# LoRA embedding product widened from a 16-row to a 128-row contraction with zero padding

A Trainium2 kernel in raw Bass, reviewed for correctness before it was run.

## The reference

~~~python
import numpy as np
import jax
import jax.numpy as jnp
def _softmax(x, axis=-1):
    return jax.nn.softmax(x, axis=axis)
def _gelu(x):
    return jax.nn.gelu(x, approximate=True)
def _silu(x):
    return jax.nn.silu(x)
def _sigmoid(x):
    return jax.nn.sigmoid(x)
def _layernorm(x, axis=-1, eps=1e-05):
    m = jnp.mean(x, axis=axis, keepdims=True)
    v = jnp.var(x, axis=axis, keepdims=True)
    return (x - m) / jnp.sqrt(v + eps)
def _scatter_add(tgt, idx, src, axis=0):
    return tgt.at[idx].add(src)
def _segment_sum(src, seg, n):
    return jax.ops.segment_sum(src, seg, n)
kernel_name = 'mk_lm_tower_d1_tok_ids1024_r4_1e805e'
def setup_inputs(seed: int=0):
    np.random.seed(seed)
    _w = jnp.asarray
    def _rec_inputs():
        import jax
        import jax.numpy as jnp
        _rk = jax.random.key(seed)
        x = jax.random.randint(jax.random.fold_in(_rk, 1), (64, 128), 0, 12564, jnp.int32)
        return x
    x = _rec_inputs()
    def _L0_tok_setup():
        import jax, jax.numpy as jnp
        import numpy as np
        VOCAB, EMBED_DIM, R = (50257, 256, 16)
        ALPHA = 32
        BATCH, SEQ = (8, 1024)
        key = jax.random.key(seed)
        k1, k2, k3, k4 = jax.random.split(key, 4)
        x = jax.random.randint(k1, (BATCH, SEQ), 0, VOCAB, dtype=jnp.int64)
        W = jax.random.normal(k2, (VOCAB, EMBED_DIM), dtype=jnp.float32)
        A = jax.random.normal(k3, (VOCAB, R), dtype=jnp.float32) * 0.01
        B = jax.random.normal(k4, (R, EMBED_DIM), dtype=jnp.float32)
        return {'x': x, 'W': W, 'A': A, 'B': B}
    _L0_tok_all = _L0_tok_setup()
    _L0_tok_in = {k: v for k, v in _L0_tok_all.items() if k in ('W', 'A', 'B')}
    del _L0_tok_all
    def _L0_attn_setup():
        import jax, jax.numpy as jnp
        import numpy as np
        D_MODEL = 256
        NUM_HEADS = 16
        DK = D_MODEL // NUM_HEADS
        key = jax.random.key(seed)
        kx, kq, kk, kv, ko = jax.random.split(key, 5)
        B, S = (4, 512)
        bound = float(np.sqrt(6.0 / (D_MODEL + D_MODEL)))
        uni = lambda k: jax.random.uniform(k, (D_MODEL, D_MODEL), jnp.float32, -bound, bound)
        return {'x': jax.random.normal(kx, (B, S, D_MODEL), jnp.float32), 'q_heads': uni(kq), 'k_heads': uni(kk), 'v_heads': uni(kv), 'output_proj': uni(ko)}
    _L0_attn_all = _L0_attn_setup()
    _L0_attn_in = {k: v for k, v in _L0_attn_all.items() if k in ('q_heads', 'k_heads', 'v_heads', 'output_proj')}
    del _L0_attn_all
    def _L0_ffn_setup():
        import jax, jax.numpy as jnp
        import numpy as np
        E = 16
        G = 4
        EPG = E // G
        K = 4
        TOPK_GROUP = 2
        PER_GROUP_K = K // TOPK_GROUP
        def _route(xf, router_w, correction_bias):
            S = xf.shape[0]
            logits = xf @ router_w.T
            scores = jax.nn.sigmoid(logits)
            sb = scores + correction_bias
            grp_top = jax.lax.top_k(sb.reshape(S, G, EPG), PER_GROUP_K)[0]
            group_scores = grp_top.sum(axis=-1)
            _, group_idx = jax.lax.top_k(group_scores, TOPK_GROUP)
            group_mask = jnp.zeros((S, G), sb.dtype).at[jnp.arange(S)[:, None], group_idx].set(1.0)
            score_mask = jnp.broadcast_to(group_mask[:, :, None], (S, G, EPG)).reshape(S, E)
            masked = jnp.where(score_mask > 0, sb, -jnp.inf)
            _, topk_idx = jax.lax.top_k(masked, K)
            w = jnp.take_along_axis(scores, topk_idx, axis=1)
            w = w / (w.sum(axis=-1, keepdims=True) + 1e-20)
            return (topk_idx, w, scores)
        key = jax.random.key(seed)
        ks = jax.random.split(key, 9)
        B, T, C, H, HS = (2, 256, 256, 64, 512)
        std = 0.02
        return {'x': jax.random.normal(ks[0], (B, T, C), jnp.float32), 'router_w': jax.random.normal(ks[1], (E, C), jnp.float32) * std, 'correction_bias': jnp.zeros((E,), jnp.float32), 'gate_w': jax.random.normal(ks[2], (E, C, H), jnp.float32) * std, 'up_w': jax.random.normal(ks[3], (E, C, H), jnp.float32) * std, 'down_w': jax.random.normal(ks[4], (E, H, C), jnp.float32) * std, 'shared_gate_w': jax.random.normal(ks[5], (HS, C), jnp.float32) * std, 'shared_up_w': jax.random.normal(ks[6], (HS, C), jnp.float32) * std, 'shared_down_w': jax.random.normal(ks[7], (C, HS), jnp.float32) * std}
    _L0_ffn_all = _L0_ffn_setup()
    _L0_ffn_in = {k: v for k, v in _L0_ffn_all.items() if k in ('router_w', 'correction_bias', 'gate_w', 'up_w', 'down_w', 'shared_gate_w', 'shared_up_w', 'shared_down_w')}
    del _L0_ffn_all
    return {'x': x, 'L0_tok_W': _L0_tok_in['W'], 'L0_tok_A': _L0_tok_in['A'], 'L0_tok_B': _L0_tok_in['B'], 'L0_attn_q_heads': _L0_attn_in['q_heads'], 'L0_attn_k_heads': _L0_attn_in['k_heads'], 'L0_attn_v_heads': _L0_attn_in['v_heads'], 'L0_attn_output_proj': _L0_attn_in['output_proj'], 'L0_ffn_router_w': _L0_ffn_in['router_w'], 'L0_ffn_correction_bias': _L0_ffn_in['correction_bias'], 'L0_ffn_gate_w': _L0_ffn_in['gate_w'], 'L0_ffn_up_w': _L0_ffn_in['up_w'], 'L0_ffn_down_w': _L0_ffn_in['down_w'], 'L0_ffn_shared_gate_w': _L0_ffn_in['shared_gate_w'], 'L0_ffn_shared_up_w': _L0_ffn_in['shared_up_w'], 'L0_ffn_shared_down_w': _L0_ffn_in['shared_down_w']}
def reference(x, L0_tok_W, L0_tok_A, L0_tok_B, L0_attn_q_heads, L0_attn_k_heads, L0_attn_v_heads, L0_attn_output_proj, L0_ffn_router_w, L0_ffn_correction_bias, L0_ffn_gate_w, L0_ffn_up_w, L0_ffn_down_w, L0_ffn_shared_gate_w, L0_ffn_shared_up_w, L0_ffn_shared_down_w):
    import jax
    import jax.numpy as jnp
    def _L0_tok_ref(x, W, A, B):
        import jax, jax.numpy as jnp
        import numpy as np
        VOCAB, EMBED_DIM, R = (50257, 256, 16)
        ALPHA = 32
        BATCH, SEQ = (8, 1024)
        scale = ALPHA / R
        origin_out = W[x]
        lora_out = scale * (A[x] @ B)
        return origin_out + lora_out
    def _L0_attn_ref(x, q_heads, k_heads, v_heads, output_proj):
        import jax, jax.numpy as jnp
        import numpy as np
        D_MODEL = 256
        NUM_HEADS = 16
        DK = D_MODEL // NUM_HEADS
        B, S, _ = x.shape
        def proj(W):
            return (x @ W.T).reshape(B, S, NUM_HEADS, DK).transpose(0, 2, 1, 3)
        q, k, v = (proj(q_heads), proj(k_heads), proj(v_heads))
        scale = 1.0 / jnp.sqrt(jnp.asarray(DK, x.dtype))
        scores = jnp.einsum('bhqd,bhkd->bhqk', q, k) * scale
        causal = jnp.triu(jnp.ones((S, S), bool), k=1)
        scores = jnp.where(causal, jnp.asarray(-jnp.inf, scores.dtype), scores)
        attn = jax.nn.softmax(scores, axis=-1)
        out = jnp.einsum('bhqk,bhkd->bhqd', attn, v)
        out = out.transpose(0, 2, 1, 3).reshape(B, S, D_MODEL)
        return out @ output_proj.T
    def _L0_ffn_ref(x, router_w, correction_bias, gate_w, up_w, down_w, shared_gate_w, shared_up_w, shared_down_w):
        import jax, jax.numpy as jnp
        import numpy as np
        E = 16
        G = 4
        EPG = E // G
        K = 4
        TOPK_GROUP = 2
        PER_GROUP_K = K // TOPK_GROUP
        def _route(xf, router_w, correction_bias):
            S = xf.shape[0]
            logits = xf @ router_w.T
            scores = jax.nn.sigmoid(logits)
            sb = scores + correction_bias
            grp_top = jax.lax.top_k(sb.reshape(S, G, EPG), PER_GROUP_K)[0]
            group_scores = grp_top.sum(axis=-1)
            _, group_idx = jax.lax.top_k(group_scores, TOPK_GROUP)
            group_mask = jnp.zeros((S, G), sb.dtype).at[jnp.arange(S)[:, None], group_idx].set(1.0)
            score_mask = jnp.broadcast_to(group_mask[:, :, None], (S, G, EPG)).reshape(S, E)
            masked = jnp.where(score_mask > 0, sb, -jnp.inf)
            _, topk_idx = jax.lax.top_k(masked, K)
            w = jnp.take_along_axis(scores, topk_idx, axis=1)
            w = w / (w.sum(axis=-1, keepdims=True) + 1e-20)
            return (topk_idx, w, scores)
        B, T, C = x.shape
        S = B * T
        xf = x.reshape(S, C)
        sg = xf @ shared_gate_w.T
        su = xf @ shared_up_w.T
        shared_out = jax.nn.silu(sg) * su @ shared_down_w.T
        topk_idx, w, _scores = _route(xf, router_w, correction_bias)
        combine = jnp.zeros((S, E), xf.dtype).at[jnp.arange(S)[:, None], topk_idx].add(w)
        g = jnp.einsum('sc,ech->esh', xf, gate_w)
        u = jnp.einsum('sc,ech->esh', xf, up_w)
        h = jax.nn.silu(g) * u
        hw = h * combine.T[:, :, None]
        routed = jnp.einsum('esh,ehc->sc', hw, down_w)
        return (shared_out + routed).reshape(B, T, C)
    h = _L0_tok_ref(x, L0_tok_W, L0_tok_A, L0_tok_B)
    h = h + _L0_attn_ref(_layernorm(h, axis=-1), L0_attn_q_heads, L0_attn_k_heads, L0_attn_v_heads, L0_attn_output_proj)
    h = h + _L0_ffn_ref(_layernorm(h, axis=-1), L0_ffn_router_w, L0_ffn_correction_bias, L0_ffn_gate_w, L0_ffn_up_w, L0_ffn_down_w, L0_ffn_shared_gate_w, L0_ffn_shared_up_w, L0_ffn_shared_down_w)
    return h
_drawn_inputs = setup_inputs
def setup_inputs(seed=0):
    import zlib
    import numpy as np
    out = dict(_drawn_inputs(seed))
    spreads = {'L0_ffn_correction_bias': (0.0, 0.8)}
    factors = {'L0_ffn_router_w': 8.0,
     'L0_ffn_gate_w': 8.0,
     'L0_ffn_up_w': 8.0,
     'L0_ffn_down_w': 8.0,
     'L0_ffn_shared_gate_w': 8.0,
     'L0_ffn_shared_up_w': 8.0,
     'L0_ffn_shared_down_w': 8.0}
    for name, (base, spread) in spreads.items():
        noise = np.random.default_rng([zlib.crc32(name.encode()), seed]).standard_normal(out[name].shape)
        drawn = base * np.exp(spread * noise) if base else spread * noise
        out[name] = jnp.asarray(drawn.astype(out[name].dtype))
    for name, factor in factors.items():
        out[name] = (out[name] * factor).astype(out[name].dtype)
    return out
~~~

## The kernel before

This version passed the check below.

Parts that the change does not touch are left out, as marked.

~~~python
from contextlib import ExitStack
import numpy as np
import concourse.bass as bass
from concourse import mybir
ALU = mybir.AluOpType
ACT = mybir.ActivationFunctionType
AX_X = mybir.AxisListType.X
F32 = mybir.dt.float32
F32R = mybir.dt.float32r
I32 = mybir.dt.int32
P = 128
SEQS = 64
PAIRS = SEQS // 2
D = 256
KC = D // P
HEADS = 16
DK = D // HEADS
RANK = 16
LORA_SCALE = 2.0
EPS = 1e-5
E = 16
EG = 4
HID = 16 * 64 + 512
CH = HID // P
CH_ROUTED = 16 * 64 // P
CHUNKS = tuple(range(CH_ROUTED, CH)) + tuple(range(CH_ROUTED))
SHARED = CH - CH_ROUTED
GT = 4
GROUPS = SEQS // GT
TOK = GT * P
NEVER = 3.0e38
W_COLS = 3 * CH * D
PIECE = W_COLS // PAIRS
PASSES = ((0, 0), (0, 1), (1, 0))
def need(eng, sem, count):
    if not isinstance(count, int) or count > 0:
        eng.wait_ge(sem, count)
def need_before(eng, met, met_count, *counts):
    counts = [(sem, n if isinstance(n, int) else eng.compute_val(n)) for sem, n in counts]
    eng.wait_ge(met, met_count)
    for sem, n in counts:
        need(eng, sem, n)
def slot(g, c, e):
    return 4 * g + 2 * c + e
def build(nc, idx_d, emb_d, lora_a_d, lora_b_d, attn_w_d, ffn_w_d, router_d, bias_d, ident_d, const_d, sel_d, out_d):
    with ExitStack() as whole:
        def keep(name, shape, dt=F32):
            return whole.enter_context(nc.sbuf_tensor(name, shape, dt))
        h = keep("h", [P, SEQS, D])
        ffn_hi = keep("ffn_hi", [P, W_COLS], F32R)
        ffn_lo = keep("ffn_lo", [P, W_COLS], F32R)
        ident = keep("ident", [P, P])
        with ExitStack() as ctx:
            attention_block(nc, ctx, h, ffn_hi, ffn_lo, ident, idx_d, emb_d, lora_a_d, lora_b_d, attn_w_d, ffn_w_d,
                            ident_d, const_d)
        with ExitStack() as ctx:
            expert_block(nc, ctx, h, ffn_hi, ffn_lo, ident, router_d, bias_d, sel_d, out_d)
def attention_block(nc, ctx, h, ffn_hi, ffn_lo, ident, idx_d, emb_d, lora_a_d, lora_b_d, attn_w_d, ffn_w_d,
                    ident_d, const_d):
    def sb(name, shape, dt=F32):
        return ctx.enter_context(nc.sbuf_tensor(name, shape, dt))
    def bank(name):
        return ctx.enter_context(nc.psum_tensor(name, [P, 512], F32))
    def sem(name):
        return ctx.enter_context(nc.semaphore(name))
    mask = sb("mask", [P, P])
    parity = sb("parity", [P, 2])
    head_sel = sb("head_sel", [HEADS, KC, P])
    idx = sb("idx", [P, SEQS], I32)
    lora_b = sb("lora_b", [RANK, D])
    attn_w = sb("attn_w", [P, 2, 4, KC, D], F32R)
    piece = sb("piece", [P, PIECE])
    minus_half = sb("minus_half", [P, 2])
    idx_pair = sb("idx_pair", [P, 2], I32)
    emb_rows = sb("emb_rows", [P, 2, D])
    a_rows = sb("a_rows", [P, 2, P])
    a_T = sb("a_T", [RANK, 2 * P])
    stats = sb("stats", [P, 2, 6])
    mean_var = sb("mean_var", [P, 2, 2])
    var_eps = sb("var_eps", [P, 2])
    rstd = sb("rstd", [P, 2])
    xn = sb("xn", [P, 2, D])
    xT = sb("xT", [P, 2, KC, 2 * P], F32R)
    qT = sb("qT", [P, 2, KC, 2 * P], F32R)
    kT = sb("kT", [P, 2, KC, 2, 2 * P], F32R)
    v_wide = sb("v_wide", [P, 2, HEADS, 2 * DK])
    probs = sb("probs", [P, HEADS, P])
    neg_max = sb("neg_max", [P, HEADS])
    sums = sb("sums", [P, HEADS])
    recip = sb("recip", [P, P])
    recip_T = sb("recip_T", [HEADS, P])
    recip_rows = sb("recip_rows", [P, KC * P])
    probs_T = sb("probs_T", [P, HEADS, P])
    attn = sb("attn", [P, KC * P])
    attn_r = sb("attn_r", [P, 2, KC * P], F32R)
    scores_ps = [bank(f"scores_ps{g}") for g in range(4)]
    turn_ps = [bank(f"turn_ps{k}") for k in range(2)]
    attn_ps = bank("attn_ps")
    misc_ps = bank("misc_ps")
    const_in, b_in, w_in, idx_in = sem("const_in"), sem("b_in"), sem("w_in"), sem("idx_in")
    rows_in, piece_in = sem("rows_in"), sem("piece_in")
    zeros_set, b_scaled, w_hi, w_lo = sem("zeros_set"), sem("b_scaled"), sem("w_hi"), sem("w_lo")
    idx_copied, rstd_ready, piece_hi, piece_lo = sem("idx_copied"), sem("rstd_ready"), sem("piece_hi"), sem("piece_lo")
    scores_done, turned, recip_turned, attn_done = sem("scores_done"), sem("turned"), sem("recip_turned"), sem("attn_done")
    a_turned, lora_done, v_done, x_turned = sem("a_turned"), sem("lora_done"), sem("v_done"), sem("x_turned")
    q_done, k_done, out_done = sem("q_done"), sem("k_done"), sem("out_done")
    masked, turn_odd_out, recip_done, recip_T_out = sem("masked"), sem("turn_odd_out"), sem("recip_done"), sem("recip_T_out")
    recip_rows_out, attn_normed, attn_hi, attn_lo = sem("recip_rows_out"), sem("attn_normed"), sem("attn_hi"), sem("attn_lo")
    a_out, embedded, stats_done, mv_done = sem("a_out"), sem("embedded"), sem("stats_done"), sem("mv_done")
    eps_added, normed, x_lo, q_lo, k_lo, added = (sem("eps_added"), sem("normed"), sem("x_lo"), sem("q_lo"),
                                                  sem("k_lo"), sem("added"))
    exps, turn_even_out, v_out, x_hi, q_hi, k_hi = (sem("exps"), sem("turn_even_out"), sem("v_out"), sem("x_hi"),
                                                    sem("q_hi"), sem("k_hi"))
    block = ctx.enter_context(nc.Block())
    @block.sync
    def _(sp):
        sp.dma_start(idx[:], idx_d).then_inc(idx_in, 16)
        sp.dma_start(ident[:], ident_d).then_inc(const_in, 16)
        sp.dma_start(probs[:].rearrange("p a b -> p (a b)"), attn_w_d).then_inc(w_in, 16)
        sp.dma_start(lora_b[:], lora_b_d).then_inc(b_in, 16)
        sp.dma_start(mask[:], const_d[:, 0:P]).then_inc(const_in, 16)
        sp.dma_start(parity[:], const_d[:, P:P + 2]).then_inc(const_in, 16)
        sp.dma_start(head_sel[:], const_d[0:HEADS, P + 2:P + 2 + KC * P].rearrange("h (c m) -> h c m", c=KC)
                     ).then_inc(const_in, 16)
        sp.dma_start(piece[:], ffn_w_d[:, 0:PIECE]).then_inc(piece_in, 16)
        with sp.Fori(1, PAIRS) as i:
            sp.wait_ge(piece_lo, i)
            sp.dma_start(piece[:], ffn_w_d[:, bass.ds(i * PIECE, PIECE)]).then_inc(piece_in, 16)
    @block.gpsimd
    def _(pool):
        def gather(pair):
            need(pool, embedded, 2 * pair)
            nc.gpsimd.tensor_copy(idx_pair[:], idx[:, bass.ds(2 * pair, 2)]).then_inc(idx_copied, 1)
            need_before(pool, idx_in, 16, (idx_copied, pair + 1))
            for s in range(2):
                at = bass.IndirectOffsetOnAxis(ap=idx_pair[:, s:s + 1], axis=0)
                nc.gpsimd.indirect_dma_start(out=emb_rows[:, s, :], out_offset=None, in_=emb_d,
                                             in_offset=at).then_inc(rows_in, 16)
                nc.gpsimd.indirect_dma_start(out=a_rows[:, s, 0:RANK], out_offset=None, in_=lora_a_d,
                                             in_offset=at).then_inc(rows_in, 16)
        def root(pair):
            pool.wait_ge(eps_added, pair + 1)
            nc.gpsimd.tensor_tensor(rstd[:], var_eps[:], minus_half[:], ALU.pow).then_inc(rstd_ready, 1)
        def split_piece(i):
            at = bass.ds(i * PIECE, PIECE)
            pool.wait_ge(piece_in, 16 * (i + 1))
            nc.gpsimd.tensor_copy(ffn_hi[:, at], piece[:]).then_inc(piece_hi, 1)
            pool.wait_ge(piece_hi, i + 1)
            nc.gpsimd.tensor_tensor(ffn_lo[:, at], piece[:], ffn_hi[:, at].bitcast(F32),
                                    ALU.subtract).then_inc(piece_lo, 1)
        nc.gpsimd.memset(a_rows[:], 0.0).then_inc(zeros_set, 1)
        nc.gpsimd.memset(minus_half[:], -0.5).then_inc(zeros_set, 1)
        nc.gpsimd.memset(v_wide[:], 0.0).then_inc(zeros_set, 1)
        nc.gpsimd.memset(recip[:], 0.0).then_inc(zeros_set, 1)
        pool.wait_ge(zeros_set, 4)
        pool.wait_ge(idx_in, 16)
        gather(0)
        root(0)
        gather(1)
        root(1)
        gather(2)
        def body(i, roots=True, gathers=True):
            split_piece(i)
            if roots:
                root(i + 2)
            if gathers:
                gather(i + 3)
        body(0)
        with pool.Fori(1, PAIRS - 3) as i:
            body(i)
        body(PAIRS - 3, gathers=False)
        body(PAIRS - 2, roots=False, gathers=False)
        body(PAIRS - 1, roots=False, gathers=False)
    @block.tensor
    def _(pe):
        def turn_a(pair):
            pe.wait_ge(rows_in, 64 * (pair + 1))
            for s in range(2):
                mm = nc.tensor.transpose(attn_ps[:, D + s * P:D + (s + 1) * P], a_rows[:, s, :], ident[:])
            mm.then_inc(a_turned, 1)
        def lora(pair):
            pe.wait_ge(a_out, pair + 1)
            need(pe, turn_odd_out, 4 * (pair - 1))
            for s in range(2):
                mm = nc.tensor.matmul(turn_ps[1][:, s * D:(s + 1) * D], a_T[:, s * P:(s + 1) * P], lora_b[:],
                                      start=True, stop=True)
            mm.then_inc(lora_done, 1)
        def turn_x(pair):
            pe.wait_ge(normed, 2 * pair + 2)
            need(pe, v_out, pair)
            for s in range(2):
# ... lines 192 to 234 left out
        def turn_probs(n, g):
            pe.wait_ge(exps, 4 * n + g + 1)
            for j in range(4):
                mm = nc.tensor.transpose(turn_ps[g % 2][:, j * P:(j + 1) * P], probs[:, 4 * g + j, :], ident[:])
            mm.then_inc(turned, 1)
        def turn_recip(n):
            pe.wait_ge(recip_done, n + 1)
            need(pe, added, n)
            nc.tensor.transpose(attn_ps[:, D:D + P], recip[:], ident[:]).then_inc(recip_turned, 1)
        def attend(n, s):
            pe.wait_ge(recip_T_out, n + 1)
            pe.wait_ge(turn_even_out, 2 * n + 2)
            pe.wait_ge(turn_odd_out, 2 * n + 2)
            for c in range(KC):
                nc.tensor.matmul(attn_ps[:, D + c * P:D + (c + 1) * P], head_sel[:, c, :], recip_T[:],
                                 start=True, stop=True)
            for c in range(KC):
                for e in range(2):
                    for g in range(4):
                        mm = nc.tensor.matmul(attn_ps[32 * g:32 * g + 32, c * P:(c + 1) * P],
                                              v_wide[:, s, 8 * c + 2 * g + e, :], probs_T[:, slot(g, c, e), :],
                                              start=(e == 0), stop=(e == 1))
            mm.then_inc(attn_done, 1)
        def project_out(n):
            pe.wait_ge(attn_lo, n + 1)
            for c in range(KC):
                for t, (a, b) in enumerate(PASSES):
                    mm = nc.tensor.matmul(attn_ps[:, 0:D], attn_r[:, a, c * P:(c + 1) * P], attn_w[:, b, 3, c, :],
                                          start=(c == 0 and t == 0), stop=(c == KC - 1 and t == 2))
            mm.then_inc(out_done, 1)
        def qk_read(pair):
            pe.wait_ge(q_hi, pair + 1)
            pe.wait_ge(q_lo, pair + 1)
            pe.wait_ge(k_hi, pair + 1)
            pe.wait_ge(k_lo, pair + 1)
        pe.wait_ge(const_in, 64)
        pe.wait_ge(zeros_set, 4)
        turn_a(0)
        pe.wait_ge(b_scaled, 1)
        lora(0)
        turn_x(0)
        pe.wait_ge(a_out, 1)
        turn_a(1)
        pe.wait_ge(w_hi, 1)
        pe.wait_ge(w_lo, 1)
        project_k(0)
        project_q(0)
        pe.wait_ge(embedded, 2)
        lora(1)
        project_v(0)
        qk_read(0)
        scores(0, 0, 0)
        scores(0, 0, 1)
        def body(i, first=False, following=True, after=True):
            a, b, before = 2 * i, 2 * i + 1, 2 * i - 1
            need(pe, turn_even_out, 4 * i)
            turn_probs(a, 0)
            if following:
                pe.wait_ge(embedded, 2 * i + 4)
            else:
                pe.wait_ge(turn_odd_out, 4 * i)
            turn_probs(a, 1)
            scores(b, 1, 0)
            if not first:
                project_out(before)
            pe.wait_ge(turn_even_out, 2 * a + 1)
            turn_probs(a, 2)
            if following:
                turn_x(i + 1)
            pe.wait_ge(turn_odd_out, 2 * a + 1)
            turn_probs(a, 3)
            if first:
                pe.wait_ge(a_out, 2)
            turn_recip(a)
            if following:
# ... lines 310 to 335 left out
            if after:
                pe.wait_ge(a_out, i + 3)
            turn_recip(b)
            if following:
# ... lines 340 to 346 left out
        body(PAIRS - 2, after=False)
        body(PAIRS - 1, following=False, after=False)
        project_out(SEQS - 1)
    @block.vector
    def _(dve):
        def mask_scores(n, *groups):
            for g in groups:
                need_before(dve, w_lo, 1, (scores_done, 4 * n + g + 1), (turned, 4 * n - 3 + g))
                for j in range(4):
                    last = nc.vector.tensor_tensor_reduce(
                        probs[:, 4 * g + j, :], scores_ps[g][:, j * P:(j + 1) * P], mask[:], 1.0, NEVER,
                        ALU.add, ALU.min, neg_max[:, 4 * g + j:4 * g + j + 1])
                last.then_inc(masked, 1)
        def invert_sums(n):
            dve.wait_ge(exps, 4 * n + 4)
            need(dve, recip_turned, n)
            nc.vector.reciprocal(recip[:, 0:HEADS], sums[:]).then_inc(recip_done, 1)
        def turn_recip(n):
            dve.wait_ge(recip_turned, n + 1)
            need(dve, attn_done, n)
            nc.vector.tensor_copy(recip_T[:], attn_ps[0:HEADS, D:D + P]).then_inc(recip_T_out, 1)
        def norm_attention(n):
            dve.wait_ge(attn_done, n + 1)
            nc.vector.tensor_copy(recip_rows[:], attn_ps[:, D:2 * D]).then_inc(recip_rows_out, 1)
            dve.wait_ge(recip_rows_out, n + 1)
            nc.vector.tensor_tensor(attn[:], attn_ps[:, 0:D], recip_rows[:], ALU.mult).then_inc(attn_normed, 1)
            dve.wait_ge(attn_normed, n + 1)
            need(dve, out_done, n)
            nc.vector.tensor_copy(attn_r[:, 0, :], attn[:]).then_inc(attn_hi, 1)
            dve.wait_ge(attn_hi, n + 1)
            nc.vector.tensor_tensor(attn_r[:, 1, :], attn[:], attn_r[:, 0, :].bitcast(F32),
                                    ALU.subtract).then_inc(attn_lo, 1)
        def copy_a(pair, out_before):
            dve.wait_ge(a_turned, pair + 1)
            need(dve, out_done, out_before)
            need(dve, lora_done, pair)
            nc.vector.tensor_copy(a_T[:], attn_ps[0:RANK, D:D + 2 * P]).then_inc(a_out, 1)
        def embed(pair):
            dve.wait_ge(lora_done, pair + 1)
            dve.wait_ge(rows_in, 64 * (pair + 1))
            for s in range(2):
                n = 2 * pair + s
                nc.vector.tensor_tensor(h[:, n, :], turn_ps[1][:, s * D:(s + 1) * D], emb_rows[:, s, :],
                                        ALU.add).then_inc(embedded, 1)
            for s in range(2):
                n = 2 * pair + s
                need_before(dve, w_lo, 1, (embedded, n + 1))
                nc.vector.bn_stats(stats[:, s, :], h[:, n, :]).then_inc(stats_done, 1)
        def average(pair):
            for s in range(2):
                n = 2 * pair + s
                need_before(dve, w_lo, 1, (stats_done, n + 1))
                nc.vector.bn_aggr(mean_var[:, s, :], stats[:, s, :]).then_inc(mv_done, 1)
            dve.wait_ge(mv_done, 2 * pair + 2)
            need(dve, rstd_ready, pair)
            nc.vector.tensor_scalar(var_eps[:], mean_var[:, :, 1], EPS, None, ALU.add).then_inc(eps_added, 1)
        def norm(pair):
            dve.wait_ge(rstd_ready, pair + 1)
            need(dve, x_turned, pair)
            for s in range(2):
                n = 2 * pair + s
                nc.vector.tensor_scalar(xn[:, s, :], h[:, n, :], mean_var[:, s, 0:1], rstd[:, s:s + 1],
                                        ALU.subtract, ALU.mult).then_inc(normed, 1)
        def add_attention(n):
            dve.wait_ge(out_done, n + 1)
            nc.vector.tensor_tensor(h[:, n, :], attn_ps[:, 0:D], h[:, n, :], ALU.add).then_inc(added, 1)
        def copy_turned(n, g):
            dve.wait_ge(turned, 4 * n + g + 1)
            need(dve, attn_done, n)
            nc.vector.tensor_copy(probs_T[:, 4 * g:4 * g + 4, :],
                                  turn_ps[1][:].rearrange("p (j q) -> p j q", j=4)).then_inc(turn_odd_out, 1)
        def low_x(pair):
            dve.wait_ge(x_turned, pair + 1)
            dve.wait_ge(x_hi, pair + 1)
            need(dve, v_done, pair)
            nc.vector.tensor_tensor(xT[:, 1].rearrange("p k n -> p (k n)"), misc_ps[:],
                                    xT[:, 0].rearrange("p k n -> p (k n)").bitcast(F32),
                                    ALU.subtract).then_inc(x_lo, 1)
        def low_q(pair):
            need(dve, scores_done, 8 * pair)
            dve.wait_ge(q_hi, pair + 1)
            nc.vector.scalar_tensor_tensor(out=qT[:, 1], in0=turn_ps[0][:].rearrange("p (c n) -> p c n", c=KC),
                                           scalar=-DK ** -0.5, in1=qT[:, 0].bitcast(F32), op0=ALU.mult,
                                           op1=ALU.subtract).then_inc(q_lo, 1)
        def low_k(pair):
            need(dve, scores_done, 8 * pair)
            dve.wait_ge(k_hi, pair + 1)
            for e in range(2):
                last = nc.vector.scalar_tensor_tensor(
                    out=kT[:, 1, :, e, :], in0=misc_ps[:].rearrange("p (c n) -> p c n", c=KC),
                    scalar=parity[:, e:e + 1], in1=kT[:, 0, :, e, :].bitcast(F32), op0=ALU.mult, op1=ALU.subtract)
            last.then_inc(k_lo, 1)
        dve.wait_ge(b_in, 16)
        nc.vector.tensor_scalar(lora_b[:], lora_b[:], LORA_SCALE, None, ALU.mult).then_inc(b_scaled, 1)
        dve.wait_ge(w_hi, 1)
        nc.vector.tensor_tensor(attn_w[:, 1].rearrange("p w k n -> p (w k n)"), probs[:].rearrange("p a b -> p (a b)"),
                                attn_w[:, 0].rearrange("p w k n -> p (w k n)").bitcast(F32),
                                ALU.subtract).then_inc(w_lo, 1)
        dve.wait_ge(const_in, 64)
        dve.wait_ge(zeros_set, 4)
        dve.wait_ge(w_lo, 1)
        copy_a(0, 0)
        embed(0)
        average(0)
        norm(0)
        low_x(0)
        copy_a(1, 0)
        low_k(0)
        low_q(0)
        embed(1)
        average(1)
        mask_scores(0, 0, 1, 2, 3)
        def body(i, first=False, following=True, after=True):
            a, b, before = 2 * i, 2 * i + 1, 2 * i - 1
            if following:
                norm(i + 1)
            copy_turned(a, 1)
            mask_scores(b, 0)
            if not first:
                add_attention(before)
            invert_sums(a)
            if following:
                low_x(i + 1)
            mask_scores(b, 1)
            copy_turned(a, 3)
            turn_recip(a)
            mask_scores(b, 2, 3)
            if following:
                low_q(i + 1)
                low_k(i + 1)
            norm_attention(a)
            copy_turned(b, 1)
            if following:
                mask_scores(b + 1, 0, 1)
            if after:
                copy_a(i + 2, a + 1)
# ... lines 483 to 502 left out
    def _(act):
        def exponents(n, g):
            act.wait_ge(masked, 4 * n + g + 1)
            if g == 0:
                need(act, recip_done, n)
            for j in range(4 * g, 4 * g + 4):
                last = nc.scalar.activation(probs[:, j, :], probs[:, j, :], ACT.Exp, bias=neg_max[:, j:j + 1],
                                            scale=-1.0, accum_out=sums[:, j:j + 1])
            last.then_inc(exps, 1)
        def copy_turned(n, g):
            act.wait_ge(turned, 4 * n + g + 1)
            need(act, attn_done, n)
            nc.scalar.activation(probs_T[:, 4 * g:4 * g + 4, :], turn_ps[0][:].rearrange("p (j q) -> p j q", j=4),
                                 ACT.Copy).then_inc(turn_even_out, 1)
        def widen_v(pair, s):
            act.wait_ge(v_done, pair + 1)
            need(act, attn_done, 2 * pair - 1 + s)
            for e in range(2):
                last = nc.scalar.activation(
                    v_wide[:, s].rearrange("p (j e) w -> p j e w", e=2)[:, :, e, e * DK:(e + 1) * DK],
                    misc_ps[:, s * D:(s + 1) * D].rearrange("p (x e w) -> p x e w", e=2, w=DK)[:, :, e, :], ACT.Copy)
            if s == 1:
                last.then_inc(v_out, 1)
        def high_x(pair):
            act.wait_ge(x_turned, pair + 1)
            need(act, v_done, pair)
            nc.scalar.activation(xT[:, 0].rearrange("p k n -> p (k n)"), misc_ps[:], ACT.Copy).then_inc(x_hi, 1)
        def high_q(pair):
            act.wait_ge(q_done, pair + 1)
            need(act, scores_done, 8 * pair)
            nc.scalar.activation(qT[:, 0], turn_ps[0][:].rearrange("p (c n) -> p c n", c=KC), ACT.Copy,
                                 scale=-DK ** -0.5).then_inc(q_hi, 1)
        def high_k(pair):
            act.wait_ge(k_done, pair + 1)
            need(act, scores_done, 8 * pair)
            for e in range(2):
                last = nc.scalar.activation(kT[:, 0, :, e, :], misc_ps[:].rearrange("p (c n) -> p c n", c=KC),
                                            ACT.Copy, scale=parity[:, e:e + 1])
            last.then_inc(k_hi, 1)
        act.wait_ge(w_in, 16)
        nc.scalar.activation(attn_w[:, 0].rearrange("p w k n -> p (w k n)"), probs[:].rearrange("p a b -> p (a b)"),
                             ACT.Copy).then_inc(w_hi, 1)
        act.wait_ge(const_in, 64)
        act.wait_ge(zeros_set, 4)
        high_x(0)
        high_k(0)
        high_q(0)
        widen_v(0, 0)
        widen_v(0, 1)
        exponents(0, 0)
        exponents(0, 1)
        def body(i, following=True):
            a, b = 2 * i, 2 * i + 1
            copy_turned(a, 0)
            exponents(a, 2)
            exponents(a, 3)
            if following:
                high_x(i + 1)
            copy_turned(a, 2)
            exponents(b, 0)
            if following:
                high_k(i + 1)
                high_q(i + 1)
            exponents(b, 1)
            copy_turned(b, 0)
            exponents(b, 2)
            exponents(b, 3)
            copy_turned(b, 2)
            if following:
                exponents(b + 1, 0)
                widen_v(i + 1, 0)
                exponents(b + 1, 1)
                widen_v(i + 1, 1)
        body(0)
        with act.Fori(1, PAIRS - 1) as i:
            body(i)
        body(PAIRS - 1, following=False)
def expert_block(nc, ctx, h, ffn_hi, ffn_lo, ident, router_d, bias_d, sel_d, out_d):
    def sb(name, shape, dt=F32):
        return ctx.enter_context(nc.sbuf_tensor(name, shape, dt))
    def bank(name):
        return ctx.enter_context(nc.psum_tensor(name, [P, 512], F32))
    def sem(name):
        return ctx.enter_context(nc.semaphore(name))
# ... lines 587 to 632 left out
    const_in, stored = sem("const2_in"), sem("stored")
    zeros_set, rstd_ready = sem("zeros2_set"), sem("rstd2_ready")
    x_turned, logits_done, score_turned, combine_turned = (sem("x2_turned"), sem("logits_done"), sem("score_turned"),
                                                           sem("combine_turned"))
# ... lines 637 to 645 left out
    @block.sync
    def _(sp):
        sp.dma_start(router_raw[:], router_d).then_inc(const_in, 16)
        sp.dma_start(expert_sel_raw[:], sel_d).then_inc(const_in, 16)
        sp.dma_start(bias[:], bias_d).then_inc(const_in, 16)
        with sp.Fori(0, GROUPS) as g:
            sp.wait_ge(y_done, 2 * g + 2)
            sp.dma_start(out_rows[:, bass.ds(GT * g, GT), :], h[:, bass.ds(GT * g, GT), :]).then_inc(stored, 16)
        sp.wait_ge(stored, 16 * GROUPS)
    @block.gpsimd
    def _(pool):
        nc.gpsimd.memset(combine_r[:], 0.0).then_inc(zeros_set, 1)
        nc.gpsimd.memset(minus_half[:], -0.5).then_inc(zeros_set, 1)
        nc.gpsimd.memset(earlier[:], 1.0).then_inc(zeros_set, 1)
        pool.wait_ge(zeros_set, 3)
        nc.gpsimd.affine_select(out=earlier[:], in_=earlier[:], compare_op=ALU.is_gt, fill=0.0, base=0,
                                pattern=[[1, E], [-1, E]], channel_multiplier=0).then_inc(zeros_set, 1)
        def root(g):
            pool.wait_ge(eps_added, g + 1)
            nc.gpsimd.tensor_tensor(rstd[:], var_eps[:], minus_half[:], ALU.pow).then_inc(rstd_ready, 1)
        with pool.Fori(0, GROUPS) as g:
            root(g)
    @block.tensor
    def _(pe):
# ... lines 670 to 687 left out
        def turn_scores(g):
            need_before(pe, zeros_set, 4, (scored, g + 1))
            for t in range(GT):
                mm = nc.tensor.transpose(misc_ps[:, t * E:(t + 1) * E], score_T[:, t * P:(t + 1) * P],
# ... lines 692 to 745 left out
        pe.wait_ge(router_lo, 1)
        pe.wait_ge(zeros_set, 4)
        turn_x(0, 0)
        turn_x(0, 1)
# ... lines 750 to 759 left out
    def _(dve):
        STEPS = 18 + 4 * GT
# ... lines 762 to 765 left out
        def average_rows(g):
            need_before(dve, zeros_set, 4, (step, STEPS * g + 1))
            for t in range(GT):
                last = nc.vector.bn_aggr(mean_var[:, t, :], stats[:, t, :])
            last.then_inc(step, 1)
            dve.wait_ge(step, STEPS * g + 2)
            nc.vector.tensor_scalar(var_eps[:], mean_var[:, :, 1], EPS, None, ALU.add).then_inc(eps_added, 1)
        def norm_rows(g):
            dve.wait_ge(rstd_ready, g + 1)
            need(dve, x_turned, 2 * g)
            for t in range(GT):
                last = nc.vector.tensor_scalar(xn[:, t, :], h[:, GT * g + t, :], mean_var[:, t, 0:1],
                                               rstd[:, t:t + 1], ALU.subtract, ALU.mult)
            last.then_inc(normed, 1)
        def low_x(g, parity, k):
# ... lines 781 to 806 left out
        def rank_groups(g):
# ... lines 808 to 816 left out
            then(tt(same, gj, gi, ALU.is_equal))
            then(tt(same, same, early, ALU.mult))
            then(tt(more, more, same, ALU.add))
            then(nc.vector.tensor_reduce(group_rank[:], more, AX_X, ALU.add))
        def mark_candidates(g):
            tt = nc.vector.tensor_tensor
            then = steps_from(g, 9)
            nc.vector.tensor_scalar(group_on[:], group_rank[:], 1.5, None, ALU.is_lt)
            then(nc.vector.tensor_scalar(group_off[:], group_rank[:], 1.5, -NEVER, ALU.is_gt, ALU.mult))
            b4 = biased[:].rearrange("p t (g i) -> p t g i", g=EG)
            c4 = candidates[:].rearrange("p t (g i) -> p t g i", g=EG)
            then(tt(c4, b4, group_on[:].unsqueeze(3).to_broadcast([P, GT, EG, 4]), ALU.mult))
            then(tt(c4, c4, group_off[:].unsqueeze(3).to_broadcast([P, GT, EG, 4]), ALU.add))
        def compare_experts(g, t):
# ... lines 831 to 836 left out
        def rank_experts(g, t):
            tt = nc.vector.tensor_tensor
            then = steps_from(g, 13 + 4 * t)
            then(tt(ties[:], ties[:], earlier[:], ALU.mult))
            then(tt(beats[:], beats[:], ties[:], ALU.add))
            then(nc.vector.tensor_reduce(rank[:, t, :], beats[:], AX_X, ALU.add))
        def weigh(g):
            then = steps_from(g, 12 + 4 * GT)
            then(nc.vector.tensor_scalar(rank[:], rank[:], 3.5, None, ALU.is_lt))
            then(nc.vector.tensor_tensor(weight[:], score[:], rank[:], ALU.mult))
            then(nc.vector.tensor_reduce(total[:], weight[:], AX_X, ALU.add))
            then(nc.vector.tensor_scalar(total[:], total[:], 1e-20, None, ALU.add))
            then(nc.vector.reciprocal(total_inv[:], total[:]))
        def split_weights(g):
            then = steps_from(g, 17 + 4 * GT)
            need(dve, combine_turned, g)
            then(nc.vector.tensor_tensor(combine[:], weight[:], total_inv[:].unsqueeze(2).to_broadcast([P, GT, E]),
                                         ALU.mult))
            nc.vector.tensor_copy(combine_hi[:], combine[:]).then_inc(combine_hi_done, 1)
            dve.wait_ge(combine_hi_done, g + 1)
# ... lines 857 to 859 left out
        def hidden(g, p):
            n = CH * g + p
            dve.wait_ge(silu_done, n + 1)
            if p >= SHARED:
                c = CHUNKS[p]
                dve.wait_ge(spread_done, CH_ROUTED * g + c + 1)
                nc.vector.tensor_tensor(scaled[:, p % 2, :], combine_ps[:], silu[:, p % 2, :],
                                        ALU.mult).then_inc(scaled_done, 1)
                dve.wait_ge(scaled_done, CH_ROUTED * g + c + 1)
                left = scaled
# ... lines 870 to 872 left out
            need(dve, hid_hi_done, n - 1)
            nc.vector.tensor_tensor(hid[:, p % 2, :], up_ps[p % 2][:], left[:, p % 2, :], ALU.mult
                                    ).then_inc(hid_done, 1)
        def low_hidden(g, p):
# ... lines 877 to 917 left out
        dve.wait_ge(const_in, 48)
        dve.wait_ge(zeros_set, 4)
        dve.wait_ge(consts_cast, 2)
        nc.vector.tensor_tensor(router_w[:, 1], router_raw[:], router_w[:, 0].bitcast(F32),
# ... lines 922 to 941 left out
    @block.scalar
    def _(act):
        def high_x(g, parity, k):
            act.wait_ge(x_turned, 2 * g + k + 1)
            need(act, up_done, CH * (g - 1))
            nc.scalar.activation(xT[:, parity, 0, k, :], misc_ps[:], ACT.Copy).then_inc(x_hi, 1)
        def score_rows(g):
            act.wait_ge(logits_done, g + 1)
            nc.scalar.activation(score_T[:], misc_ps[0:E, :], ACT.Sigmoid).then_inc(scored, 1)
        def copy_combine(g):
            act.wait_ge(combine_turned, g + 1)
            need(act, spread_done, CH_ROUTED * g)
            nc.scalar.activation(combine_T[:], misc_ps[0:2 * E, :], ACT.Copy).then_inc(combine_T_out, 1)
        def gated(g, p):
            act.wait_ge(gate_done, CH * g + p + 1)
            need(act, hid_done, CH * g + p - 1)
            nc.scalar.activation(silu[:, p % 2, :], gate_ps[p % 2][:], ACT.Silu).then_inc(silu_done, 1)
        def high_hidden(g, p):
            act.wait_ge(hid_done, CH * g + p + 1)
            need(act, down_done, CH * g + p - 1)
            nc.scalar.activation(hid_hi[:, p % 2, :], hid[:, p % 2, :], ACT.Copy).then_inc(hid_hi_done, 1)
        def experts(g, parity, first=False, routes=True):
            for p in range(CH):
# ... lines 965 to 970 left out
                if routes and p == 4:
                    score_rows(g + 1)
        act.wait_ge(const_in, 48)
        nc.scalar.activation(router_w[:, 0], router_raw[:], ACT.Copy).then_inc(consts_cast, 1)
        nc.scalar.activation(expert_sel[:], expert_sel_raw[:], ACT.Copy).then_inc(consts_cast, 1)
# ... lines 976 to 979 left out
        experts(0, 0, first=True)
        with act.Fori(0, GROUPS // 2 - 1) as j:
            experts(2 * j + 1, 1)
            experts(2 * j + 2, 0)
        experts(GROUPS - 1, 1, routes=False)
def kernel(x, L0_tok_W, L0_tok_A, L0_tok_B, L0_attn_q_heads, L0_attn_k_heads, L0_attn_v_heads, L0_attn_output_proj,
# ... lines 986 to 1014 left out
    arrays = {
        "idx": np.ascontiguousarray(np.asarray(x).T),
        "emb": np.ascontiguousarray(L0_tok_W),
        "lora_a": np.ascontiguousarray(L0_tok_A),
        "lora_b": np.ascontiguousarray(L0_tok_B),
        "attn_w": np.ascontiguousarray(np.concatenate(attn_w, axis=1)),
        "ffn_w": np.ascontiguousarray(ffn_w),
# ... lines 1022 to 1028 left out
    args = [nc.dram_tensor(f"in_{name}", a.shape, mybir.dt.from_np(a.dtype), kind="ExternalInput").ap()
            for name, a in arrays.items()]
    out = nc.dram_tensor("out", (SEQS * P, D), F32, kind="ExternalOutput").ap()
# ... lines 1032 to 1035 left out
~~~

## The change

The LoRA term of the embedding is computed with operands that fill all 128 partitions instead of only the 16 rank rows. `lora_b` becomes a zeroed [128, 256] tile whose first 16 rows receive the scaled matrix from a separate landing buffer, `lora_b_raw`. `a_T` takes the whole transposed block, whose rows above 16 come from the zeroed columns of `a_rows`. The count on `zeros_set` grows by one for the extra memset, and its first increment releases the scaling on VectorE.

~~~diff
--- before.py
+++ after.py
@@ -66,16 +66,17 @@
     mask = sb("mask", [P, P])
     parity = sb("parity", [P, 2])
     head_sel = sb("head_sel", [HEADS, KC, P])
     idx = sb("idx", [P, SEQS], I32)
-    lora_b = sb("lora_b", [RANK, D])
+    lora_b_raw = sb("lora_b_raw", [RANK, D])
+    lora_b = sb("lora_b", [P, D])
     attn_w = sb("attn_w", [P, 2, 4, KC, D], F32R)
     piece = sb("piece", [P, PIECE])
     minus_half = sb("minus_half", [P, 2])
     idx_pair = sb("idx_pair", [P, 2], I32)
     emb_rows = sb("emb_rows", [P, 2, D])
     a_rows = sb("a_rows", [P, 2, P])
-    a_T = sb("a_T", [RANK, 2 * P])
+    a_T = sb("a_T", [P, 2 * P])
     stats = sb("stats", [P, 2, 6])
     mean_var = sb("mean_var", [P, 2, 2])
     var_eps = sb("var_eps", [P, 2])
     rstd = sb("rstd", [P, 2])
@@ -116,9 +117,9 @@
     def _(sp):
         sp.dma_start(idx[:], idx_d).then_inc(idx_in, 16)
         sp.dma_start(ident[:], ident_d).then_inc(const_in, 16)
         sp.dma_start(probs[:].rearrange("p a b -> p (a b)"), attn_w_d).then_inc(w_in, 16)
-        sp.dma_start(lora_b[:], lora_b_d).then_inc(b_in, 16)
+        sp.dma_start(lora_b_raw[:], lora_b_d).then_inc(b_in, 16)
         sp.dma_start(mask[:], const_d[:, 0:P]).then_inc(const_in, 16)
         sp.dma_start(parity[:], const_d[:, P:P + 2]).then_inc(const_in, 16)
         sp.dma_start(head_sel[:], const_d[0:HEADS, P + 2:P + 2 + KC * P].rearrange("h (c m) -> h c m", c=KC)
                      ).then_inc(const_in, 16)
@@ -147,13 +148,14 @@
             nc.gpsimd.tensor_copy(ffn_hi[:, at], piece[:]).then_inc(piece_hi, 1)
             pool.wait_ge(piece_hi, i + 1)
             nc.gpsimd.tensor_tensor(ffn_lo[:, at], piece[:], ffn_hi[:, at].bitcast(F32),
                                     ALU.subtract).then_inc(piece_lo, 1)
+        nc.gpsimd.memset(lora_b[:], 0.0).then_inc(zeros_set, 1)
         nc.gpsimd.memset(a_rows[:], 0.0).then_inc(zeros_set, 1)
         nc.gpsimd.memset(minus_half[:], -0.5).then_inc(zeros_set, 1)
         nc.gpsimd.memset(v_wide[:], 0.0).then_inc(zeros_set, 1)
         nc.gpsimd.memset(recip[:], 0.0).then_inc(zeros_set, 1)
-        pool.wait_ge(zeros_set, 4)
+        pool.wait_ge(zeros_set, 5)
         pool.wait_ge(idx_in, 16)
         gather(0)
         root(0)
         gather(1)
@@ -267,9 +269,9 @@
             pe.wait_ge(q_lo, pair + 1)
             pe.wait_ge(k_hi, pair + 1)
             pe.wait_ge(k_lo, pair + 1)
         pe.wait_ge(const_in, 64)
-        pe.wait_ge(zeros_set, 4)
+        pe.wait_ge(zeros_set, 5)
         turn_a(0)
         pe.wait_ge(b_scaled, 1)
         lora(0)
         turn_x(0)
@@ -379,9 +381,9 @@
         def copy_a(pair, out_before):
             dve.wait_ge(a_turned, pair + 1)
             need(dve, out_done, out_before)
             need(dve, lora_done, pair)
-            nc.vector.tensor_copy(a_T[:], attn_ps[0:RANK, D:D + 2 * P]).then_inc(a_out, 1)
+            nc.vector.tensor_copy(a_T[:], attn_ps[:, D:D + 2 * P]).then_inc(a_out, 1)
         def embed(pair):
             dve.wait_ge(lora_done, pair + 1)
             dve.wait_ge(rows_in, 64 * (pair + 1))
             for s in range(2):
@@ -436,15 +438,16 @@
                     out=kT[:, 1, :, e, :], in0=misc_ps[:].rearrange("p (c n) -> p c n", c=KC),
                     scalar=parity[:, e:e + 1], in1=kT[:, 0, :, e, :].bitcast(F32), op0=ALU.mult, op1=ALU.subtract)
             last.then_inc(k_lo, 1)
         dve.wait_ge(b_in, 16)
-        nc.vector.tensor_scalar(lora_b[:], lora_b[:], LORA_SCALE, None, ALU.mult).then_inc(b_scaled, 1)
+        dve.wait_ge(zeros_set, 1)
+        nc.vector.tensor_scalar(lora_b[0:RANK], lora_b_raw[:], LORA_SCALE, None, ALU.mult).then_inc(b_scaled, 1)
         dve.wait_ge(w_hi, 1)
         nc.vector.tensor_tensor(attn_w[:, 1].rearrange("p w k n -> p (w k n)"), probs[:].rearrange("p a b -> p (a b)"),
                                 attn_w[:, 0].rearrange("p w k n -> p (w k n)").bitcast(F32),
                                 ALU.subtract).then_inc(w_lo, 1)
         dve.wait_ge(const_in, 64)
-        dve.wait_ge(zeros_set, 4)
+        dve.wait_ge(zeros_set, 5)
         dve.wait_ge(w_lo, 1)
         copy_a(0, 0)
         embed(0)
         average(0)
@@ -542,9 +545,9 @@
         act.wait_ge(w_in, 16)
         nc.scalar.activation(attn_w[:, 0].rearrange("p w k n -> p (w k n)"), probs[:].rearrange("p a b -> p (a b)"),
                              ACT.Copy).then_inc(w_hi, 1)
         act.wait_ge(const_in, 64)
-        act.wait_ge(zeros_set, 4)
+        act.wait_ge(zeros_set, 5)
         high_x(0)
         high_k(0)
         high_q(0)
         widen_v(0, 0)
~~~

## The check

The check is the build for the chip, then a run in the instruction-level simulator with its race detector on. The run must end, and the outputs must be finite and agree with the reference within bounds. The ways it can end:

A. it passes
B. a data race: two accesses to the same memory (SBUF, PSUM or DRAM) that nothing orders, a PSUM bank conflict among them
C. a semaphore race: a wait that different increments can meet, or an increment or clear that is not ordered with a wait and can change what the wait sees
D. deadlock or hang: instructions wait on each other for ever, whether the build finds the cycle, the simulator stops, or the run times out
E. NaN or inf turns up in an output or on the way
F. wrong values: finite, but they differ from the reference by more than the check allows
G. a read of memory that was never written or still holds another tile's data, or an access out of bounds
H. the build refuses the kernel: no space, an operand or instruction that the hardware rules do not allow, or a check of the builder such as low-precision accumulation
I. the chip stops the program with an error

## The review, before the run

**`lora_b`: three engines.** GpSimd clears all of it with `nc.gpsimd.memset(lora_b[:], 0.0).then_inc(zeros_set, 1)`. VectorE then overwrites rows 0 to 15, and TensorE reads all 128 rows.
- Memset before scaling: `dve.wait_ge(zeros_set, 1)` stands in front of the `tensor_scalar`. The `lora_b` memset is the first of the five, so the first increment belongs to it.
- Scaling before matmul: `pe.wait_ge(b_scaled, 1)` precedes `lora(0)`.
- Rows 16 to 127 before matmul: `pe.wait_ge(zeros_set, 5)` precedes `turn_a(0)`.
- The load now lands in `lora_b_raw`, so the DMA cannot collide with the memset. `dve.wait_ge(b_in, 16)` covers its only reader.

**`zeros_set` counts.** There are five memsets, each adding one. The visible full waits on Pool, PE, DVE and ACT all moved from 4 to 5. The expert block has its own semaphore, `zeros2_set`, with three memsets and an `affine_select`, so its waits for 4 stay right.

The wait for 1 is the least trusted place. It is a partial wait on a GpSimd semaphore while four more increments may follow. It is sound if one engine's increments arrive in program order. Each Q7 core takes its instructions in order and an instruction completes only when all eight are done, so the second memset cannot signal first. The passing version already relies on such order for VectorE, where `embed` waits for `embedded` at `n + 1` after issuing two increments.

**`a_T` and uninitialised reads.** `copy_a` now reads `attn_ps[:, D:D + 2 * P]` on 128 partitions. `turn_a` transposes `a_rows[:, s, :]`, which is [128, 128], so both halves were already written on all 128 partitions. Columns 16 to 127 of `a_rows` are zero from the memset, and the gathers write only `0:RANK`. `pool.wait_ge(zeros_set, 5)` precedes the first gather. Rows 16 to 127 of `a_T` are therefore zeros on every trip, never NaN, and they meet zero rows of `lora_b`.

**`a_T` reuse.** `need(dve, lora_done, pair)` holds the overwrite until the previous product has read it. `lora` waits for `a_out` at `pair + 1`. Neither count changes.

**PSUM bank `attn_ps`.** The VectorE read now touches quadrants 1 to 3 as well as 0.
- `project_out`, `turn_recip` and the broadcast matmuls of `attend` write all partitions, so the old read of quadrant 0 already had to be ordered against them.
- The single-quadrant writes in `attend` follow `recip_T_out`, hence follow `turn_recip`.
- `turn_recip(b)` follows `pe.wait_ge(a_out, i + 3)`, and the first `turn_recip` follows `pe.wait_ge(a_out, 2)`.
- On the other side, `need(dve, out_done, out_before)` keeps `project_out` ahead. The wider read fits the same window.

**Deadlock.** The new VectorE wait depends only on Pool's first instruction, which waits for nothing. No cycle appears.

**Space.** The four kept tiles take 64 + 36 + 36 + 0.5 = 136.5 KiB per partition. The attention tiles come to about 67.25 KiB with padding. Widening `lora_b` and `a_T` costs nothing, because a narrow tile already reserves its bytes on all partitions. `lora_b_raw` adds 1 KiB, for about 204.75 KiB. The Trainium skill's page on SBUF leaves about 208 KiB after the descriptor scratch, so it fits with about 3 KiB to spare.

**Shapes and hardware rules.** The stationary operand is [128, 128], the moving operand [128, 256] and the output 256 columns per half bank. Both sides of the scaling are [16, 256] and start at partition 0. GpSimd touches only SBUF.

**Numerics.** The extra 112 terms are exact zeros. Only summation order could move an ulp, and a router tie flipping on that is unlikely.

Chances: A 90%, B 2%, C 3%, D 1%, E 0.5%, F 1.5%, G 0.5%, H 1.3%, I 0.2%.

Forecast: A.

## The result

The version passed the check.

## Which parts matter

Each of these was run through the same check:

- the change without its part at lines 77 to 120 (from `a_T = sb("a_T", [RANK, 2 * P])`) of the kernel before: was refused by the build ("AssertionError: in_.size() = 4096, out.size() = 32768 in_.shape = (16, 256), out.shape = (128, 256) /   line 1035, in kernel: build(nc, *args, out) /   line 54, in build: attention_block(nc, ctx, h, ffn_hi, ffn_lo, ident, idx_d, emb_d, lora_a_d, lora_b_d, attn_w_d, ffn_w_d,")
- the change without its part at lines 151 to 155 (from `nc.gpsimd.memset(a_rows[:], 0.0).then_inc(zeros_set, 1)`) of the kernel before: deadlocked ("DeadlockException: Deadlock detected! / simulate(): machine quiescent with 7 timeline(s) still parked — deadlock: /   core 0 I-101: parked on DeviceAcquire { device: Engine { engine: Pool, component: WAIT_STAGE }, role: OTHER, parts: DeviceParts { mask: 65535, mode: 0 } }")
- the change without its part at lines 383 to 440 (from `nc.vector.tensor_copy(a_T[:], attn_ps[0:RANK, D:D + 2 * P]).then_inc(a`) of the kernel before: was refused by the build ("AssertionError: tensor_copy partition size mismatch: AP[0] has 128 partitions, AP[1] has 16 partitions /   line 54, in build: attention_block(nc, ctx, h, ffn_hi, ffn_lo, ident, idx_d, emb_d, lora_a_d, lora_b_d, attn_w_d, ffn_w_d, /   line 352, in attention_block: @block.vector")

## Why

The change adds two things to the LoRA product, the zero fill of `lora_b` and a landing buffer for its load. It also makes one PSUM read wider. The full version passed. The three runs with a part left out show that its pieces are coupled, but they do not test each ordering alone.

**`lora_b` has two writers.** Pool clears the tile with `nc.gpsimd.memset(lora_b[:], 0.0).then_inc(zeros_set, 1)`, the first of five memsets. VectorE runs `dve.wait_ge(zeros_set, 1)` before it writes `lora_b[0:RANK]`. The first increment belongs to the `lora_b` memset only because that memset stands first. Placed fifth with the same wait, it could clear the scaled rows or race with them (not run). TensorE reads all 128 rows after `pe.wait_ge(zeros_set, 5)` and `pe.wait_ge(b_scaled, 1)`.

**The landing buffer.** `lora_b_raw` keeps the load apart from the memset and gives the load a destination of its own shape. The run without lines 77 to 120 kept the old `sp.dma_start(lora_b[:], lora_b_d)` against a 128-row tile. The build refused it with "in_.shape = (16, 256), out.shape = (128, 256)", which fits that load. The narrow `a_T` would give the opposite sizes, a 16-row output and a 128-row input.

**The count of `zeros_set`.** Pool's five memsets meet the waits for 5 on Pool, PE, DVE and ACT. The run without lines 151 to 155 has four memsets and Pool's old wait for 4, while the other engines ask for 5.
- In code order, PE stops at `pe.wait_ge(zeros_set, 5)`, in front of `turn_a(0)`. DVE stops at its wait for 5, in front of `copy_a(0, 0)`, unless it is held earlier.
- Pool passes its wait for 4, issues `gather(0)`, and in `root(0)` waits for `eps_added`. DVE gives that in `average(0)`, after its own wait for 5.
- No fifth increment exists, so nobody moves. The printed parked entry on Pool's WAIT_STAGE agrees with this, but does not name the wait.

That deadlock came before the missing zeros could matter. What unwritten rows 16 to 127 of `lora_b` would do was not run. The simulator fills unwritten memory with NaN.

**`a_T` and its source.** `turn_a` already transposed `a_rows[:, s, :]`, a 128 by 128 block, so the wider `attn_ps[:, D:D + 2 * P]` reads written bytes. Columns 16 to 127 of `a_rows` stay zero, since the gathers write only `a_rows[:, s, 0:RANK]`. The extra 112 products are zero times zero. The run without lines 383 to 440 kept the 16-partition read against the 128-partition `a_T`, and the build refused it: "AP[0] has 128 partitions, AP[1] has 16 partitions".

**The wider PSUM read.** `copy_a` now touches all four quadrants of `attn_ps`. In front of it stand `dve.wait_ge(a_turned, pair + 1)` and `need(dve, out_done, out_before)`. Behind it, PE runs `pe.wait_ge(a_out, i + 3)` before `turn_recip(b)`, and `attend` waits for `recip_T_out`. These waits order whole instructions, so they hold for any quadrant. Part of the PE body is left out, so for the rest the evidence is the passing run with its race detector on.

**Space.** The tiles come to about 204.75 KiB per partition, and the build accepted them.

**Not settled.** No run dropped `dve.wait_ge(zeros_set, 1)` alone or, with all five memsets in place, left one engine's wait at 4. A stale 4 on PE might still be covered, because `turn_a` waits for `rows_in` and Pool gathers only after its own wait for 5.

## On a chip

The partial wait on `zeros_set` needs Pool's memsets to signal in program order; the Trainium skill's TensorE page calls GpSimd strict FIFO per Q7 core, and its GPSIMD page says an instruction completes only when all eight cores are done, which supports it. No chip run is shown, so values on silicon and any effect on speed from the 128-row contraction stay open.

## The review in hindsight

The forecast was A, and the version passed. The deciding step was matching each new access to a line. `dve.wait_ge(zeros_set, 1)` was tied to the memset that stands first, all four full waits were counted against five memsets, and the wider `a_T` was traced back to a transpose that already filled 128 partitions.

The place named as least trusted, the partial wait, was the right one to study, since it depends on the order of Pool's memsets. The runs with parts left out never isolate it. The count argument is borne out by the deadlock when the added memset is gone. The space sum of about 204.75 KiB agrees with a build that accepted the tiles.

For the PSUM window the review leaned partly on the older read of quadrant 0 having been ordered. Its waits on `a_out` and `out_done` are the direct evidence in the printed code, and they were quoted. No real flaw shows.

## What to carry to other kernels

When a setup step is added to a shared semaphore, count its increments and every engine's wait again: with one memset gone and the waits on PE, DVE and ACT left at 5, the kernel deadlocked. A wait for less than the full count names a producer only if the increments arrive in a known order, so check that they do and which instruction comes first. When an operand is padded to more partitions, follow the new rows back to what writes them, and give a narrower load a destination of its own shape; a load whose destination and source differed in size, and a `tensor_copy` whose destination and source had different partition counts, were refused by the build.
